# A change to a kernel

A Trainium2 kernel in Tile for eight cores. Each change is traced through the code before it is run; then its result is given, and at the end why.

## The inputs

From the reference program:

~~~python
kernel_name = 'mk_sandwich_d1_jaxref_r4_9863d5'
~~~

The reference program's inputs, by name, type and shape, before any split over the cores:

~~~text
L0_attn_hidden_states: bfloat16 [2, 2048, 1024]
L0_attn_w_qkv: bfloat16 [1536, 1024]
L0_attn_b_qkv: bfloat16 [1536]
L0_attn_w_dense: bfloat16 [1024, 1024]
L0_attn_b_dense: bfloat16 [1024]
L0_ffn_W_base: bfloat16 [1024, 1024]
L0_ffn_b_base: bfloat16 [1024]
L0_ffn_W_router: bfloat16 [8, 1024]
L0_ffn_A: bfloat16 [8, 16, 1024]
L0_ffn_B: bfloat16 [8, 1024, 16]
~~~

## The kernel

This version passes the check below. Parts that the changes do not touch are left out, as marked.

~~~python
import functools
import itertools
import numpy as np
import ml_dtypes
from concourse import mybir
import concourse.bass as bass
from concourse.masks import make_identity
ACT = mybir.ActivationFunctionType
ALU = mybir.AluOpType
F32 = mybir.dt.float32
BF = mybir.dt.bfloat16
# ... lines 12 to 18 stand in the diff
        "L0_attn_hidden_states": ("core_a", None, None),
        "L0_attn_w_qkv": (None, ALL8),
        "L0_attn_w_dense": (None, ("core_a", "core_b")),
        "L0_ffn_W_base": (None, ALL8),
        "L0_ffn_W_router": (None, ALL8),
# ... lines 24 to 49 left out
def kernel(tc, ins, outs):
# ... lines 51 to 70 left out
    with (
        tc.tile_pool(name="const", bufs=1) as cst,
        tc.tile_pool(name="wts", bufs=1) as wts,
        tc.tile_pool(name="work", bufs=2) as wk,
        tc.tile_pool(name="pp", bufs=4) as ppool,
        tc.tile_pool(name="small", bufs=3) as sm,
        tc.tile_pool(name="psS", bufs=2, space=bass.MemoryType.PSUM) as psS,
        tc.tile_pool(name="psV", bufs=2, space=bass.MemoryType.PSUM) as psV,
        tc.tile_pool(name="psO", bufs=1, space=bass.MemoryType.PSUM) as psO,
    ):
        WKV = wts.tile([128, 8, 512], BF, name="WKV")
# ... lines 82 to 88 left out
        with tc.collective(replica_groups=G, shared_outs=shared, sems=22) as cc:
            sems = list(cc.sems)
            def bcast(dst, src, pattern, acq):
                s = sems.pop(0)
                inc = cc.remote_dma_broadcast_einops(dst, src, remote_sem=s, repeat=pattern)
                cc.wait_inc(s, inc, acquire=[acq])
            warm_in = cst.tile([1, 8], F32, name="warm_in")
            ctab = cst.tile([128, 320], BF, name="ctab")
            ident, perm, cmask = ctab[:, 0:128], ctab[:, 128:256], ctab[:, 256:320]
# ... lines 98 to 136 left out
                nc.gpsimd.memset(iota8[:, e : e + 1], float(e))
            nc.gpsimd.memset(KGv[:, :, 0, :], 0.0)
            def banks(*tags):
                turn = itertools.cycle(tags)
                def get(dt_, n):
# ... lines 142 to 147 stand in the diff
                return wk.tile([128, 1288], BF, tag="stage", name="stage", bufs=3)[:, :n]
            order = tc.manual_schedule()
            order.__enter__()
            def warm(n):
                ps = psS.tile([128, 1024], F32, tag="S", name="warm")
                for _ in range(n):
                    nc.tensor.matmul(ps[:, 0:320], lhsT=ident, rhs=ctab[:], start=True, stop=True)
            ptw = [None, None]
            for e in (1, 0):
                ptw[e] = psS.tile([128, 1024], F32, tag="S", name="ptw")[:].bitcast(BF)[:, 0:1024]
                for n in range(8):
                    nc.tensor.transpose(ptw[e][:, n * 96 : n * 96 + 96], w_nat[:, 2 * n + e, :], ident[0:96, 0:96])
# ... lines 160 to 163 left out
            bcast(WKV[:], mkv, "R p c -> S p R c", WKV[:])
            mq = stage(1024)
            mqv = mq.rearrange("p (h b k d) -> p h b k d", h=2, b=4, k=4)
            for h in range(2):
# ... lines 168 to 171 left out
                bcast(wq, mq[:, h * 512 : h * 512 + 512], "R p c -> S p R c", wq)
# ... lines 173 to 184 left out
            pt = bank_a(BF, 1024)
# ... lines 186 to 199 left out
            def stats():
                return sm.tile([128, 2, 6], F32, tag="st", name="st")
            def moments(st):
                mv = sm.tile([128, 2], F32, tag="mv", name="mv")
                nc.vector.bn_aggr(out=mv[:], in_=st[:].rearrange("p a b -> p (a b)"))
                return mv[:, 0:1], rstd_of(mv)
# ... lines 206 to 223 left out
            class Rope:
                def __init__(self, dst3, ps, bias_cols, nblk, t, act):
                    self.dst3, self.ps, self.nblk, self.t = dst3, ps, nblk, t
                    self.qb = wk.tile([128, 512], BF, tag="qb", name="qb")[:, : 128 * nblk]
                    if act:
                        for b in range(nblk):
                            blk = slice(b * 128, b * 128 + 128)
# ... lines 231 to 233 left out
                    else:
                        nc.vector.tensor_tensor(
                            out=self.blocks(self.qb),
                            in0=self.blocks(ps),
                            in1=bias_cols.unsqueeze(2).broadcast_to([128, nblk, 128]),
                            op=ALU.add,
# ... lines 240 to 242 left out
                def turn(self):
                    nblk = self.nblk
                    nc.tensor.matmul(self.ps, lhsT=perm, rhs=self.qb, start=True, stop=True)
                    t1 = wk.tile([128, 512], BF, tag="t1", name="t1")[:, : 128 * nblk]
                    t2 = wk.tile([128, 512], BF, tag="t2", name="t2")[:, : 128 * nblk]
                    cos = rope[:, self.t, 0].unsqueeze(1).broadcast_to([128, nblk, 128])
                    sin = rope[:, self.t, 1].unsqueeze(1).broadcast_to([128, nblk, 128])
                    nc.vector.tensor_tensor(out=self.blocks(t1), in0=self.blocks(self.qb), in1=cos, op=ALU.mult)
                    nc.vector.tensor_tensor(out=self.blocks(t2), in0=self.blocks(self.ps), in1=sin, op=ALU.mult)
                    four = lambda a: a.rearrange("p (b j q) -> p b j q", b=nblk, j=2)
                    nc.vector.tensor_tensor(out=self.dst3, in0=four(t1), in1=four(t2), op=ALU.add)
            VGf = VG[:, :, :, :].rearrange("r b p f -> (r b) p f")
            src_dv, src_sp = [], []
            for r in range(4):
                for eng, c, b4, dst in ((nc.vector, c_dv, b4_dv, src_dv), (nc.sync, c_sp, b4_sp, src_sp)):
                    if r == 0:
                        dst.append(eng.snap((b4 + c) * 9 + 1))
                    else:
                        dst.append(eng.snap((b4 + (c + r) % 4) * 9 + (c + r) // 4))
            is3 = nc.sync.snap((c_sp + 1) // 4)
            row3 = nc.sync.snap((b4_sp + 3) * 9)
            xnT, Kd, Vd = [], {}, {}
# ... lines 265 to 284 stand in the diff
                for h in range(2):
                    for k in range(8):
                        nc.tensor.matmul(
                            bank[:, h * 128 : h * 128 + 128],
                            lhsT=WKV[:, k, h * 128 : h * 128 + 128],
                            rhs=xT[:, k, :],
# ... lines 291 to 297 stand in the diff
                    turn = Rope(kdst3, bank[:, 0:256], biasT[:, 8:10], 2, t, act)
                vps = ps(F32, 256) if act else bank[:, 256:512]
# ... lines 300 to 308 stand in the diff
                    turn = Rope(kdst3, bank[:, 0:256], biasT[:, 8:10], 2, t, act)
                kdst = KGv[:, :, 1 + 2 * t : 3 + 2 * t, :].rearrange("p r b f -> p r (b f)")
                ksend = lambda: bcast(kdst, kown[:].rearrange("p j h q -> p (j h q)"), "R p f -> S p R f", kdst)
                if act:
                    ksend()
                vown = wk.tile([128, 8, 33], BF, tag="vown", name="vown")
                nc.gpsimd.memset(vown[:, :, 32:33], 1.0)
                vsrc = vps.rearrange("p (k d) -> p k d", k=8)
                if act:
# ... lines 318 to 329 stand in the diff
                vd = wts.tile([128, 2, 2, 264], BF, name="Vd%d" % t)
                for r in range(4):
                    nc.vector.tensor_copy(out=kd[:, :, :, r, :], in_=KG[:, bass.ds(src_dv[r] + 2 * t, 2)])
                    nc.sync.dma_start(
                        out=vd[(r % 2) * 64 : (r % 2) * 64 + 64, :, r // 2, :],
                        in_=VGf[bass.ds(src_sp[r] + 2 * t, 2)].rearrange("b p f -> p b f"),
                    )
                for i in range(2):
                    Kd[2 * t + i] = kd[:, i]
                    Vd[2 * t + i] = vd[:, i]
                if t < 2:
                    nc.vector.tensor_copy(
                        out=KX[:, :, t, :],
                        in_=KG[:, bass.ds((b4_dv + 3) * 9 + 2 + 2 * t, 1)].rearrange("p b h k -> p (b h) k"),
                    )
                todo = (
                    ((VX56[0:64], row3 + is3 * 2), (VX56[64:128], row3 + 2), (VX7[0:64], row3 + 2)),
                    ((VX7[64:128], row3 + is3 * 4),),
                )
                for dst, off in todo[t] if t < 2 else ():
                    nc.sync.dma_start(out=dst, in_=VGf[bass.ds(off, 1)].rearrange("b p f -> (b p) f"))
# ... lines 351 to 353 left out
            def load_tail():
                wd_nat = nat["wd_nat"] = wts.tile([128, 8, 2, 64], BF, name="wd_nat")
                h2_sp = nc.sync.snap(pid_sp % 2)
                wdv = w_dense[:, :].rearrange("(n p) (k h d) -> h p n k d", p=128, k=2, h=2)
                for k in range(2):
                    nc.sync.dma_start(
                        out=wd_nat[:, :, k, :], in_=wdv[bass.ds(h2_sp, 1), :, :, k].rearrange("h p n d -> (h p) n d")
                    )
                wb_nat = nat["wb_nat"] = wts.tile([128, 8, 128], BF, name="wb_nat")
                nc.sync.dma_start(out=wb_nat[:], in_=W_base[:, :].rearrange("(n p) d -> p n d", p=128))
                a_nat = nat["a_nat"] = wts.tile([128, 128], BF, name="a_nat")
                nc.sync.dma_start(out=a_nat[:], in_=A_in[:, :, :].rearrange("e r d -> (e r) d"))
                r_nat = nat["r_nat"] = wts.tile([8, 128], BF, name="r_nat")
                nc.sync.dma_start(out=r_nat[:], in_=W_router[:, :])
                bb_nat = nat["bb_nat"] = wts.tile([128, 8, 16], BF, name="bb_nat")
                nc.sync.dma_start(out=bb_nat[:], in_=B_in[:, :, :].rearrange("e o r -> o e r"))
                nc.sync.dma_start(out=bd_b[:], in_=b_dense[:].rearrange("(o f) -> o f", o=1).broadcast_to([128, 1024]))
                nc.sync.dma_start(out=bb_b[:], in_=b_base[:].rearrange("(o f) -> o f", o=1).broadcast_to([128, 1024]))
            def tail_weights(ps):
                yield ("gap", 4)
                wd_nat, wb_nat, a_nat, r_nat, bb_nat = (nat[k] for k in ("wd_nat", "wb_nat", "a_nat", "r_nat", "bb_nat"))
                md = stage(1024)
                pt = ps(BF, 1024)
                for n in range(8):
                    nc.tensor.transpose(
                        pt[:, n * 128 : n * 128 + 128], wd_nat[:, n].rearrange("p k d -> p (k d)"), ident
                    )
                nc.vector.tensor_copy(out=md, in_=pt)
                yield 0.5
                bcast(WD[:], md, "R p f -> S p R f", WD[:])
                yield ("gap", 1)
                mf = stage(1288)
                pt = ps(BF, 1024)
                for n in range(8):
                    nc.tensor.transpose(pt[:, n * 128 : n * 128 + 128], wb_nat[:, n], ident)
                nc.vector.tensor_copy(out=mf[:, 0:1024], in_=pt)
                yield 0.5
                yield ("gap", 1)
                pt = ps(BF, 1024)
                nc.tensor.transpose(pt[:, 0:128], a_nat[:], ident)
                nc.tensor.transpose(pt[:, 128:136], r_nat[:], ident[0:8, 0:8])
                nc.tensor.transpose(pt[:, 136:264], bb_nat[:].rearrange("p e r -> p (e r)"), ident)
                nc.vector.tensor_copy(out=mf[:, 1024:1288], in_=pt[:, 0:264])
                yield 0.2
                bcast(WF[:], mf, "R p f -> S p R f", WF[:])
# ... lines 399 to 409 stand in the diff
                    c0 = (h * 4 + blk) * 128
                    for k in range(8):
                        nc.tensor.matmul(
                            bank[:, blk * 128 : blk * 128 + 128],
                            lhsT=WQ[:, k, c0 : c0 + 128],
                            rhs=xnT[t][:, k, :],
# ... lines 416 to 427 stand in the diff
            def attention(slots, maxima=None):
                todo = []
                step = 0
                def flush(upto):
                    while todo and todo[0][0] <= upto:
                        todo.pop(0)[1]()
                for j in slots:
                    t, jj = j // 2, j % 2
                    if jj == 0:
                        ctxT[t] = wk.tile([128, 8, 128], BF, tag="ctxT", name="ctxT", bufs=4)
                    yield ("slot", j)
                    mrow = maxima(j) if maxima is not None else None
                    for u in range(2):
                        tiles = [(j, 0), (j, 1)] + [(i, a) for i in range(max(0, j - 3), j) for a in range(2)]
                        if j == 5 or j == 7:
                            tiles.append("x")
                        if j == 6:
                            tiles.append("x6")
                        grp = Group(j, u, len(tiles))
                        diag = None
                        for n, tl in enumerate(tiles):
                            if tl == "x6" and mrow is None:
                                part = (PX[u][64:128], VX56[64:128])
                            else:
                                part = scores(j, u, tl, mrow)
                                step += 1
                            last = n == len(tiles) - 1
                            if n == 0:
                                diag = part
                            else:
                                todo.append((step + 2, functools.partial(grp.weigh, *part)))
                            if last:
                                todo.append((step + 2, functools.partial(grp.weigh, *diag)))
                                todo.append((step + 2, grp.normalise))
                                todo.append((step + 4, grp.transpose))
                            flush(step)
                            yield None
                flush(step + 9)
            def scores(j, u, tl, mrow):
                t, jj = j // 2, j % 2
# ... lines 468 to 473 stand in the diff
                    krows = slice(64, 128)
                last = mrow is None
                for h in range(2):
                    for bk in range(2):
                        r = 2 * u + bk
                        rows = slice(32 * r, 32 * r + 32)
                        o = S[:, bk * 512 + h * 256 : bk * 512 + h * 256 + 256]
                        rhs = q[rows, jj, h].rearrange("p b q -> p (b q)")
                        if tl == "x" and j == 5 or tl == "x6":
                            mine = slice(64, 128) if tl == "x6" else slice(0, 64)
                            nc.tensor.matmul(o[mine], lhsT=KX[rows, h, 0, :], rhs=rhs, start=True, stop=last)
                            if mrow is None:
                                rhs6 = QT[3][rows, 0, h].rearrange("p b q -> p (b q)")
                                nc.tensor.matmul(o[64:128], lhsT=KX[rows, h, 0, :], rhs=rhs6, start=True, stop=True)
                        elif tl == "x":
                            nc.tensor.matmul(
                                o, lhsT=KX[rows, h].rearrange("p n k -> p (n k)"), rhs=rhs, start=True, stop=last
                            )
                        else:
                            i, a = tl
                            lk = Kd[i][rows, h, 2 * a : 2 * a + 2, :].rearrange("p r k -> p (r k)")
                            nc.tensor.matmul(o, lhsT=lk, rhs=rhs, start=True, stop=last)
                        if mrow is not None:
                            for p in range(2):
                                g = bk * 4 + h * 2 + p
                                nc.tensor.matmul(
                                    S[krows, g * 128 : g * 128 + 128],
                                    lhsT=SEL[0][:, g, krows],
                                    rhs=mrow[u][:],
# ... lines 503 to 534 left out
            class Group:
# ... lines 536 to 538 left out
                def weigh(self, P, V):
# ... lines 540 to 542 left out
                    for h in range(2):
                        for bk in range(2):
                            kv = 4 * h + 2 * self.u + bk
                            for p in range(2):
                                c0 = bk * 512 + h * 256 + p * 128
                                nc.tensor.matmul(
                                    self.acc[:, h * 4 + bk * 2 + p, :],
                                    lhsT=P[:, c0 : c0 + 128],
                                    rhs=V[:, kv * 33 : kv * 33 + 33],
# ... lines 552 to 563 left out
                def transpose(self):
                    t, jj = self.j // 2, self.j % 2
                    pt = self.bank[:, 264:392].bitcast(BF)
                    cf = self.cn[:].rearrange("p g d -> p (g d)")
                    for h in range(2):
                        nc.tensor.transpose(pt[:, h * 128 : h * 128 + 128], cf[:, h * 128 : h * 128 + 128], ident)
                    dst = ctxT[t][:].rearrange("p (h u e) t -> p u h e t", h=2, u=2)[:, self.u]
                    nc.vector.tensor_copy(
# ... lines 572 to 578 stand in the diff
                for u in range(2):
                    mneg = sm.tile([128, 8], F32, tag="mneg", name="mneg")
                    for bk in range(2):
                        rows = slice(32 * (2 * u + bk), 32 * (2 * u + bk) + 32)
                        for h in range(2):
                            for p in range(2):
                                g = bk * 4 + h * 2 + p
                                lq = QT[t][rows, jj, h, 2 * p : 2 * p + 2, :].rearrange("p e q -> p (e q)")
                                S = psS.tile([128, 1024], F32, tag="S", name="S")
                                win = list(range(max(0, j - 3), j + 1))
                                for n, i in enumerate(win):
                                    o = S[:, n * 256 : n * 256 + 256]
# ... lines 591 to 593 left out
                                    if i == j:
                                        nc.tensor.matmul(
                                            o[:, 0:64], lhsT=ident, rhs=cmask, start=False, stop=True, skip_group_check=True
                                        )
                                m2 = sm.tile([128, 2], F32, tag="m2", name="m2")
                                nc.vector.tensor_reduce(
                                    out=m2[:, 0:1], in_=S[:, 0 : 256 * len(win)], axis=mybir.AxisListType.X, op=ALU.max
                                )
                                if j >= 5:
                                    n0, vm = {5: (1, VMX[:, 0:64]), 6: (1, VMX[:, 64:128]), 7: (2, VMX[:, 128:256])}[j]
                                    o = bank_a(F32, 64 * n0)
# ... lines 605 to 615 left out
                    pt = bank_b(BF, 128)
# ... lines 617 to 621 left out
            def route(hp):
                lg = sm.tile([128, 136], F32, tag="lg", name="lg", bufs=2)
                nc.vector.tensor_copy(out=lg[:], in_=hp)
                mx = sm.tile([128, 8], F32, tag="mx", name="mx")
                ix = sm.tile([128, 8], mybir.dt.uint32, tag="ix", name="ix")
                nc.vector.max_with_indices(mx[:], ix[:], lg[:, 128:136])
                df = sm.tile([128, 1], F32, tag="df", name="df")
                nc.vector.tensor_tensor(out=df[:], in0=mx[:, 1:2], in1=mx[:, 0:1], op=ALU.subtract)
                ee = sm.tile([128, 1], F32, tag="ee", name="ee")
                nc.gpsimd.tensor_tensor(out=ee[:], in0=euler[:], in1=df[:], op=ALU.pow)
                ixf = sm.tile([128, 2], F32, tag="ixf", name="ixf")
                nc.vector.tensor_copy(out=ixf[:], in_=ix[:, 0:2])
                yield ("gap", 2)
                ep = sm.tile([128, 1], F32, tag="ep", name="ep")
                nc.vector.tensor_scalar(out=ep[:], in0=ee[:], scalar1=1.0, scalar2=0.5, op0=ALU.add, op1=ALU.mult)
                ww = sm.tile([128, 2], F32, tag="ww", name="ww")
                nc.vector.reciprocal(out=ww[:, 0:1], in_=ep[:])
                nc.vector.tensor_tensor(out=ww[:, 1:2], in0=ww[:, 0:1], in1=ee[:], op=ALU.mult)
                g1 = sm.tile([128, 8], F32, tag="g1", name="g1")
                g2 = sm.tile([128, 8], F32, tag="g2", name="g2")
                for g, n in ((g1, 0), (g2, 1)):
                    nc.vector.tensor_scalar(
                        out=g[:], in0=iota8[:], scalar1=ixf[:, n : n + 1], scalar2=ww[:, n : n + 1],
                        op0=ALU.is_equal, op1=ALU.mult,
                    )
                nc.vector.tensor_tensor(out=g1[:], in0=g1[:], in1=g2[:], op=ALU.add)
                hw = sm.tile([128, 128], BF, tag="hw", name="hw", bufs=2)
                nc.vector.tensor_tensor(
                    out=hw[:].rearrange("p (e r) -> p e r", e=8),
                    in0=lg[:, 0:128].rearrange("p (e r) -> p e r", e=8),
                    in1=g1[:].unsqueeze(2).broadcast_to([128, 8, 16]),
                    op=ALU.mult,
                )
                return hw
            def post(t, fin, ps_):
                y = wk.tile([128, 1024], BF, tag="y", name="y")
                st = stats()
                for n in range(2):
                    ps = ps_(F32, 512)
# ... lines 661 to 667 stand in the diff
                mr = moments(st)
                yield ("gap", 2)
                yn = wk.tile([128, 1024], BF, tag="yn", name="yn")
                scaled(yn[:], y[:], mr)
                x1 = wk.tile([128, 1024], BF, tag="x1", name="x1")
                nc.vector.tensor_tensor(out=x1[:], in0=yn[:], in1=xt[:, t, :], op=ALU.add)
                yield ("gap", 1)
                st = stats()
                for n in range(2):
                    nc.vector.bn_stats(out=st[:, n, :], in_=x1[:, half(n)])
                mr = moments(st)
                yield ("gap", 3)
                xn = wk.tile([128, 1024], BF, tag="xn", name="xn")
                scaled(xn[:], x1[:], mr)
                yield ("gap", 2)
                xT = wk.tile([128, 8, 128], BF, tag="x1T", name="x1T")
                transposed(xT[:], xn[:], ps_(BF, 1024))
                yield 0.5
                yield ("gap", 2)
                hp = ps_(F32, 136)
# ... lines 688 to 700 stand in the diff
                    ps = ps_(F32, 512)
# ... lines 702 to 708 stand in the diff
                    yield 0.22
                    yield ("gap", 1)
                mr = moments(st)
                yield ("gap", 2)
                yn = wk.tile([128, 1024], BF, tag="yn", name="yn")
                scaled(yn[:], y2[:], mr)
                fin.append(wk.tile([128, 1024], BF, tag="fin", name="fin"))
                nc.vector.tensor_tensor(out=fin[0][:], in0=yn[:], in1=x1[:], op=ALU.add)
            def post_last(t, fin, between):
                ps_all = banks("acc", "acc")
                def shift_of(mr):
                    b = sm.tile([128, 1], F32, tag="shift", name="shift")
                    nc.vector.tensor_scalar(
                        out=b[:], in0=mr[0], scalar1=mr[1][:], scalar2=-1.0, op0=ALU.mult, op1=ALU.mult
                    )
                    return b
                S = psS.tile([128, 1024], F32, tag="S", name="S")
                st = stats()
                for n in range(2):
                    for k in range(8):
                        nc.tensor.matmul(S[:, half(n)], lhsT=ctxT[t][:, k, :], rhs=WD[:, k, half(n)], start=(k == 0), stop=False)
                    nc.tensor.matmul(S[:, half(n)], lhsT=ones1[:], rhs=bd_b[0:1, half(n)], start=False, stop=True)
                    nc.vector.bn_stats(out=st[:, n, :], in_=S[:, half(n)])
                    yield 1.9
                warm(14)
                mr = moments(st)
                z = wk.tile([128, 1024], BF, tag="y", name="y")
                st = stats()
# ... lines 737 to 742 left out
                mr = moments(st)
                warm(14)
                yield 1.9
                xn = wk.tile([128, 1024], BF, tag="xn", name="xn")
# ... lines 747 to 750 left out
                hp = ps_all(F32, 136)
                for k in range(8):
                    nc.tensor.matmul(hp, lhsT=xT[:, k, :], rhs=WF[:, k, 1024:1160], start=(k == 0), stop=(k == 7))
                S = psS.tile([128, 1024], F32, tag="S", name="S")
# ... lines 755 to 758 left out
                hw = yield from route(hp)
# ... lines 760 to 762 left out
                pt = ps_all(BF, 128)
                nc.tensor.transpose(pt, hw[:], ident)
                hwT = sm.tile([128, 128], BF, tag="hwT", name="hwT", bufs=2)
                nc.vector.tensor_copy(out=hwT[:], in_=pt)
                st = stats()
                for n in range(2):
                    nc.tensor.matmul(
                        S[:, half(n)], lhsT=hwT[:], rhs=WF[:, 4 * n : 4 * n + 4, 1160:1288], start=False, stop=True
                    )
                    nc.vector.bn_stats(out=st[:, n, :], in_=S[:, half(n)])
                mr = moments(st)
                b2 = shift_of(mr)
                yn = wk.tile([128, 1024], BF, tag="yn", name="yn")
                f = wk.tile([128, 1024], BF, tag="fin", name="fin")
                nc.scalar.activation(
                    out=yn[:, half(1)], in_=S[:, half(1)], func=ACT.Identity, scale=mr[1][:], bias=b2[:]
                )
                nc.vector.scalar_tensor_tensor(
                    out=yn[:, half(0)], in0=S[:, half(0)], scalar=mr[1][:], in1=x1[:, half(0)], op0=ALU.mult, op1=ALU.add
                )
                nc.vector.tensor_scalar(out=f[:, half(0)], in0=yn[:, half(0)], scalar1=b2[:], scalar2=None, op0=ALU.add)
                nc.vector.tensor_tensor(out=f[:, half(1)], in0=yn[:, half(1)], in1=x1[:, half(1)], op=ALU.add)
                fin.append(f)
            def store(t):
                for b in range(2):
                    ov = out[b].rearrange("(j c i) f -> j c i f", c=4, i=64)
                    for jj in range(2):
                        nc.sync.dma_start(
# ... lines 791 to 797 stand in the diff
                bcast(OB[t][:, :, :], fin[0][:], "R p f -> S R p f", OB[t][:, :, :])
                store(t)
            def finish_last(t, between):
                fin = []
                yield from post_last(t, fin, between)
                for n in range(2):
                    bcast(OL[n][:, :, :], fin[0][:, half(n)], "R p f -> S R p f", OL[n][:, :, :])
                for n in range(2):
                    for b in range(2):
                        ov = out[b].rearrange("(j c i) f -> j c i f", c=4, i=64)
                        for jj in range(2):
                            (nc.sync if jj else nc.scalar).dma_start(
                                out=ov[2 * t + jj, :, :, half(n)], in_=OL[n][4 * b : 4 * b + 4, jj * 64 : jj * 64 + 64, :]
                            )
            def drain(g):
                for _ in g:
                    pass
            class Thread:
                def __init__(self, *parts):
                    self.parts, self.sleep = list(parts), 0
                def advance(self, keep=0):
                    while len(self.parts) > keep:
                        try:
                            got = next(self.parts[0])
                        except StopIteration:
                            self.parts.pop(0)
                            continue
                        if isinstance(got, tuple):
                            self.sleep = got[1]
# ... lines 827 to 889 stand in the diff
                    th.sleep -= 1
                for th in threads:
                    while credit > 0 and th.sleep <= 0:
                        cost = th.advance()
# ... lines 894 to 899 stand in the diff
                nc.vector.tensor_reduce(out=rr[:, 0:1], in_=recf, axis=mybir.AxisListType.X, op=ALU.min)
                nc.vector.tensor_reduce(out=rr[:, 1:2], in_=recf, axis=mybir.AxisListType.X, op=ALU.max)
                bad = sm.tile([128, 2], BF, tag="bad", name="bad")
                nc.vector.tensor_scalar(
# ... lines 904 to 908 left out
                fps = bank_a(F32, 2)
                nc.tensor.matmul(fps, lhsT=onesb[:], rhs=bad[:], start=True, stop=True)
                fl = sm.tile([128, 16], BF, tag="fl", name="fl")
                nc.gpsimd.memset(fl[:], 0.0)
                nc.vector.tensor_copy(out=fl[:, 0:2], in_=fps)
                bcast(FL[:], fl[:], "R p f -> S p R f", FL[:])
                fsum = sm.tile([128, 1], F32, tag="fsum", name="fsum")
                nc.vector.tensor_reduce(
                    out=fsum[:], in_=FL[:].rearrange("p r f -> p (r f)"), axis=mybir.AxisListType.X, op=ALU.add
                )
                flag = sm.tile([128, 1], mybir.dt.int32, tag="flag", name="flag")
                nc.vector.tensor_copy(out=flag[:], in_=fsum[:])
# ... lines 921 to 927 stand in the diff
                        try:
                            next(th)
                        except StopIteration:
                            tail.remove(th)
                    else:
                        for _ in range(3):
                            th.advance()
                        if not th.parts:
                            tail.remove(th)
# ... lines 937 to 939 left out
            with tc.If(unsafe > 0):
                SEL[0] = stage(1024)[0:16, :].rearrange("p (g m) -> p g m", g=8)
                nc.sync.dma_start(out=SEL[0], in_=sel_dram[:, :, :])
# ... lines 943 to 945 left out
                for i in range(8):
                    pt = bank_a(BF, 256)
                    for a in range(2):
                        nc.tensor.transpose(pt[0:1, a * 128 : a * 128 + 128], Vd[i][:, a, 32:33], ident)
                    nc.vector.tensor_scalar(
                        out=VM[i], in0=pt[0:1, :], scalar1=-1.0, scalar2=1e30, op0=ALU.add, op1=ALU.mult
                    )
                pt = bank_a(BF, 256)
                for n, vx in enumerate((VX56, VX7)):
                    nc.tensor.transpose(pt[0:1, n * 128 : n * 128 + 128], vx[:, 32:33], ident)
                nc.vector.tensor_scalar(
                    out=VMX, in0=pt[0:1, :], scalar1=-1.0, scalar2=1e30, op0=ALU.add, op1=ALU.mult
                )
                again, total = sems.pop(0), 0
# ... lines 960 to 966 stand in the diff
                cc.wait_inc(again, total, acquire=[o[:] for o in OB])
                for t in range(4):
                    store(t)
~~~

## The check

Each version is built for the chip and then run in the instruction-level simulator with its race detector on. The run must end, and the outputs must be finite and agree with the reference within bounds. A version can fail by a data race, a semaphore race, a deadlock, NaN or inf, wrong values, a read of memory that it has not written, or a refusal by the build. The simulator fills memory that was never written with NaN and refuses most reads of bytes that still belong to an earlier tile. Tile gives a tile its slot at its first write; tiles of one tag take their slots in the order in which the code first writes them, while other ready work may be reordered; a deadlock over slots is found when the kernel is built.

## Change 1, to the kernel above

~~~diff
--- before.py
+++ after.py
@@ -12,7 +12,8 @@
 ALL8 = ("core_a", "core_b", "hbm")
 EPS = 1e-5
 SM_SCALE = 1.0 / 32.0
-PACE = 0.42
+PACE = 0.55
+WARM = 0.16
 SAFE_LO, SAFE_HI = 1e-25, 1e25
 def input_shard_spec():
     return {
@@ -142,6 +143,7 @@
                     tag = next(turn)
                     t_ = (psV if tag == "acc" else psO).tile([128, 512], F32, tag=tag, name="p_" + tag)
                     return t_[:].bitcast(dt_)[:, :n] if dt_ != F32 else t_[:, :n]
+                get.skip = lambda: next(turn)
                 return get
             bank_a, bank_b, bank_all = banks("oA"), banks("oB"), banks("oA", "oB", "acc", "acc")
             def stage(n):
@@ -265,20 +267,23 @@
             KX = wts.tile([128, 2, 2, 64], BF, name="KX")
             VX56 = wts.tile([128, 264], BF, name="VX56")
             VX7 = wts.tile([128, 264], BF, name="VX7")
-            def norm_x(t, ps, act=False):
+            pend = []
+            def settle():
+                while pend:
+                    pend.pop(0)()
+            def norm_stats(t):
                 st = stats()
                 for n in range(2):
                     nc.vector.bn_stats(out=st[:, n, :], in_=xt[:, t, half(n)])
-                mr = moments(st)
-                yield ("gap", 2)
+                return moments(st)
+            def norm_scale(t, mr):
                 xn = wk.tile([128, 1024], BF, tag="xn", name="xn")
                 scaled(xn[:], xt[:, t, :], mr)
-                yield ("gap", 1)
+                return xn
+            def norm_turn(t, xn, ps, act=False):
                 xT = wts.tile([128, 8, 128], BF, name="xnT%d" % t)
                 transposed(xT[:], xn[:], ps(BF, 1024), act)
                 xnT.append(xT)
-                yield 0.5
-                yield ("gap", 1)
             def piece(t, ps, act=False):
                 xT = xnT[t]
                 bank = ps(F32, 512)
@@ -291,7 +296,7 @@
                             start=(k == 0),
                             stop=(k == 7),
                         )
-                    yield 0.44
+                    yield 0.53
                 kown = wk.tile([128, 2, 2, 64], BF, tag="kown", name="kown")
                 kdst3 = kown[:].rearrange("p j h q -> p h j q")
                 if act:
@@ -300,9 +305,9 @@
                 for k in range(8):
                     nc.tensor.matmul(vps, lhsT=xT[:, k, :], rhs=WKV[:, k, 256:512], start=(k == 0), stop=False)
                     if k == 3:
-                        yield 0.44
                         if act:
                             turn.turn()
+                        yield 0.53
                 nc.tensor.matmul(vps, lhsT=ones1[:], rhs=bv[:], start=False, stop=True)
                 yield 0.6
                 if not act:
@@ -318,12 +323,17 @@
                     nc.scalar.copy(out=vown[:, :, 0:32], in_=vsrc)
                 else:
                     nc.vector.tensor_copy(out=vown[:, :, 0:32], in_=vsrc)
-                    yield ("gap", 1)
-                    turn.turn()
-                    ksend()
-                    yield 0.11
                 vdst = VG[:, 1 + 2 * t : 3 + 2 * t, :, :].rearrange("r b p f -> r (b p) f")
-                bcast(vdst, vown[:].rearrange("p k d -> p (k d)"), "R p f -> S R p f", vdst)
+                def rest():
+                    if not act:
+                        turn.turn()
+                        ksend()
+                    bcast(vdst, vown[:].rearrange("p k d -> p (k d)"), "R p f -> S R p f", vdst)
+                    sent.add(t)
+                if act:
+                    rest()
+                else:
+                    pend.append(rest)
                 return kown
             def gather(t):
                 kd = wts.tile([128, 2, 2, 4, 64], BF, name="Kd%d" % t)
@@ -399,11 +409,6 @@
                 yield ("gap", 6)
                 sent.add("weights")
             QT = [wts.tile([128, 2, 2, 4, 64], BF, name="QT%d" % t) for t in range(4)]
-            def project_q(t, ps, act=False):
-                while len(xnT) <= t:
-                    yield ("gap", 1)
-                for h in range(2):
-                    yield from project_half(t, h, ps, act)
             def project_half(t, h, ps, act=False):
                 bank = ps(F32, 512)
                 for blk in range(4):
@@ -416,12 +421,11 @@
                             start=(k == 0),
                             stop=(k == 7),
                         )
-                    yield 0.44
+                    if blk == 1:
+                        settle()
+                    yield 0.53
                 turn = Rope(QT[t][:, :, h].rearrange("p j b q -> p b j q"), bank, biasT[:, 4 * h : 4 * h + 4], 4, t, act)
-                yield ("gap", 1)
-                turn.turn()
-                yield 0.22
-                yield ("gap", 1)
+                pend.append(turn.turn)
             PX = [wts.tile([128, 1024], BF, name="PX%d" % u) for u in range(2)]
             REC = wts.tile([128, 16, 8], F32, name="REC")
             ctxT = {}
@@ -468,6 +472,10 @@
                 q = QT[t]
                 S = psS.tile([128, 1024], F32, tag="S", name="S")
                 krows = slice(0, 128)
+                if mrow is None and spent[0] < WARM:
+                    n = int((WARM - spent[0]) * 1950)
+                    nc.tensor.matmul(S[:, 0:n], lhsT=ident, rhs=WKV[:, 0, 0:n], start=True, stop=True)
+                spent[0] = 0.0
                 if mrow is not None and tl == "x" and j == 5:
                     krows = slice(0, 64)
                 elif tl == "x6":
@@ -572,7 +580,7 @@
                         out=dst[:, :, :, jj * 64 : jj * 64 + 64], in_=pt.rearrange("p (h e q) -> p h e q", h=2, e=2)
                     )
                     done.add((self.j, self.u))
-            done, SEL = set(), [None]
+            done, SEL, spent, sent = set(), [None], [0.0], set()
             def row_maxima(j):
                 t, jj = j // 2, j % 2
                 out_ = []
@@ -661,7 +669,7 @@
                     for k in range(8):
                         nc.tensor.matmul(ps, lhsT=ctxT[t][:, k, :], rhs=WD[:, k, half(n)], start=(k == 0), stop=(k == 7))
                         if k % 2:
-                            yield 0.44
+                            yield 0.53
                     nc.vector.tensor_tensor(out=y[:, half(n)], in0=ps, in1=bd_b[:, half(n)], op=ALU.add)
                     nc.vector.bn_stats(out=st[:, n, :], in_=y[:, half(n)])
                     yield ("gap", 1)
@@ -688,13 +696,8 @@
                 for k in range(8):
                     nc.tensor.matmul(hp, lhsT=xT[:, k, :], rhs=WF[:, k, 1024:1160], start=(k == 0), stop=(k == 7))
                 yield 0.5
-                hw = yield from route(hp)
-                yield ("gap", 2)
-                pt = ps_(BF, 128)
-                nc.tensor.transpose(pt, hw[:], ident)
-                hwT = sm.tile([128, 128], BF, tag="hwT", name="hwT", bufs=2)
-                nc.vector.tensor_copy(out=hwT[:], in_=pt)
-                yield ("gap", 1)
+                gate = route(hp)
+                next(gate)
                 y2 = wk.tile([128, 1024], BF, tag="y", name="y")
                 st = stats()
                 for n in range(2):
@@ -702,7 +705,17 @@
                     for k in range(8):
                         nc.tensor.matmul(ps, lhsT=xT[:, k, :], rhs=WF[:, k, half(n)], start=(k == 0), stop=False)
                         if k % 2:
-                            yield 0.44
+                            yield 0.53
+                        if n == 0 and k == 5:
+                            hw = run(gate)
+                    if n == 0:
+                        yield ("gap", 1)
+                        pt = ps_(BF, 128)
+                        nc.tensor.transpose(pt, hw[:], ident)
+                        hwT = sm.tile([128, 128], BF, tag="hwT", name="hwT", bufs=2)
+                        nc.vector.tensor_copy(out=hwT[:], in_=pt)
+                        ps_.skip()
+                        yield ("gap", 2)
                     nc.tensor.matmul(ps, lhsT=hwT[:], rhs=WF[:, 4 * n : 4 * n + 4, 1160:1288], start=False, stop=True)
                     nc.vector.tensor_tensor(out=y2[:, half(n)], in0=ps, in1=bb_b[:, half(n)], op=ALU.add)
                     nc.vector.bn_stats(out=st[:, n, :], in_=y2[:, half(n)])
@@ -791,7 +804,7 @@
                             out=ov[2 * t + jj], in_=OB[t][4 * b : 4 * b + 4, jj * 64 : jj * 64 + 64, :]
                         )
             def finish(t, ps):
-                while "weights" not in sent or not {(2 * t + jj, u) for jj in range(2) for u in range(2)} <= done:
+                while not {(2 * t + jj, u) for jj in range(2) for u in range(2)} <= done:
                     yield ("gap", 1)
                 fin = []
                 yield from post(t, fin, ps)
@@ -827,63 +840,62 @@
                             return None
                         return got
                     return None
-            def kv(t, ps):
-                yield from norm_x(t, ps)
-                yield from piece(t, ps)
-                sent.add(t)
-            def gathers(ts):
-                for t in ts:
+            def gathers():
+                yield ("gap", 2)
+                gather(1)
+                for t in (2, 3):
                     while t not in sent:
                         yield ("gap", 1)
-                    yield ("gap", 6)
+                    yield ("gap", 7)
                     gather(t)
-                    yield 0.05
-            sent = set()
+                    yield 0.01
             def run(g):
                 while True:
                     try:
                         next(g)
                     except StopIteration as stop:
                         return stop.value
+            def early(ps):
+                for t in (2, 3):
+                    mr = norm_stats(t)
+                    yield from project_half(t - 1, 0, ps)
+                    xn = norm_scale(t, mr)
+                    yield from project_half(t - 1, 1, ps)
+                    yield ("gap", 1)
+                    norm_turn(t, xn, ps)
+                    settle()
+                    yield 0.75
+                    yield ("gap", 2)
+                    yield from piece(t, ps)
+                    if t == 2:
+                        continue
+                for h in range(2):
+                    yield from project_half(3, h, ps)
+                yield ("gap", 1)
+                settle()
+                yield ("gap", 1)
+                yield from tail_weights(ps)
             warm(8)
-            run(norm_x(0, bank_all, True))
-            n1 = norm_x(1, bank_all, True)
-            next(n1)
+            norm_turn(0, norm_scale(0, norm_stats(0)), bank_all, True)
             kown0 = run(piece(0, bank_all, True))
-            run(n1)
-            run(piece(1, bank_all, True))
             behind(kown0[0:1, 0, 0, 0:1], xt[0:1, 2, 0:1], xt[64:65, 2, 0:1], rope[0:1, 2, 0, 0:1])
             load_x(2, 4)
             load_rope(2, 4)
-            warm(6)
-            h0, h1 = (project_half(0, h, bank_all, True) for h in range(2))
-            for _ in range(5):
-                next(h0)
-            for _ in range(4):
-                next(h1)
-            run(h0)
-            run(h1)
             gather(0)
-            def first_gather():
-                load_tail()
-                yield ("gap", 2)
-                gather(1)
-                yield 0.05
-            thread_a = Thread(project_q(1, bank_a), project_q(2, bank_a), project_q(3, bank_a), finish(1, bank_a))
-            thread_b = Thread(
-                kv(2, bank_b), kv(3, bank_b), tail_weights(bank_b), finish(0, bank_b), finish(2, bank_b)
-            )
-            thread_c = Thread(first_gather(), gathers((2,)), gathers((3,)))
-            threads = (thread_a, thread_b, thread_c)
-            left = {2: ((thread_a, 3), (thread_c, 2)), 4: ((thread_b, 4), (thread_a, 2), (thread_c, 1)), 5: ((thread_b, 3), (thread_a, 1)), 6: ((thread_c, 0),)}
-            credit, forced = 0.0, []
+            run(project_half(0, 0, bank_all, True))
+            run(project_half(0, 1, bank_all, True))
+            mr1 = norm_stats(1)
+            settle()
+            norm_turn(1, norm_scale(1, mr1), bank_all, True)
+            run(piece(1, bank_all, True))
+            load_tail()
+            bank_ab = banks("oA", "oB")
+            thread_a = Thread(early(bank_ab), finish(0, bank_ab), finish(1, bank_ab), finish(2, bank_ab))
+            thread_c = Thread(gathers())
+            threads = (thread_a, thread_c)
+            credit = 0.0
             for got in attention(range(8)):
                 if got is not None:
-                    for th, n in left.get(got[1], ()):
-                        while len(th.parts) > n:
-                            forced.append((got[1], threads.index(th)))
-                            th.sleep = 0
-                            th.advance(n)
                     continue
                 credit = min(credit + PACE, 1.0)
                 for th in threads:
@@ -894,6 +906,7 @@
                         if cost is None:
                             break
                         credit -= cost
+                        spent[0] += cost
             def check_range():
                 rr = sm.tile([128, 2], F32, tag="rr", name="rr")
                 recf = REC[:].rearrange("p n g -> p (n g)")
@@ -921,7 +934,7 @@
                 flags.append(flag)
             flags = []
             last = finish_last(3, check_range)
-            tail = [last, thread_a, thread_b]
+            tail = [last, thread_a]
             while tail:
                 for th in list(tail):
                     if th is last:
@@ -960,7 +973,7 @@
                 for t in range(4):
                     drain(attention((2 * t, 2 * t + 1), row_maxima))
                     fin = []
-                    drain(post(t, fin, bank_a))
+                    drain(post(t, fin, bank_ab))
                     total += cc.remote_dma_broadcast_einops(
                         OB[t][:, :, :], fin[0][:], remote_sem=again, repeat="R p f -> S R p f"
                     )
~~~

### Trace

1. Hunks in order.
   - `PACE` becomes 0.55 and `WARM` is new. `get.skip` advances a bank cycle by one tag.
   - `norm_x` splits into `norm_stats`, `norm_scale`, `norm_turn`. `pend`/`settle` hold deferred rotations.
   - `project_half` and, without `act`, `piece` defer `turn.turn()`, and `piece` then also its K/V broadcasts. `project_q` goes.
   - `scores` adds a warm-up matmul into `S[:, 0:n]`.
   - `done, SEL, spent, sent` are created together.
   - `post` overlaps `route` with the base matmuls. `finish` drops its "weights" test.
   - The opening order is new. One thread `early` plus three `finish` runs on `bank_ab`, `gathers` is the other, and the forcing table `left` is gone.
   - Fewer tail threads; the fallback uses `bank_ab`.

2. New names. `run` is defined before any `post` is advanced. `sent` exists before `rest` runs. `skip` exists on every `get`, so `ps_.skip()` works for `bank_ab`. `spent` precedes every trip of `scores`. Nothing printed still needs `thread_b` or `project_q`.

3. Opening bank order with `bank_all` = oA, oB, acc, acc. `norm_turn(0)` takes oA; `piece(0)` takes oB and acc. `project_half(0,0)` takes acc and defers its turn. `project_half(0,1)` takes oA, and its `if blk == 1: settle()` finishes the acc turn. The bare `settle()` finishes oA. `norm_turn(1)` takes oB; `piece(1)` takes acc, acc. No tag with a deferred access comes round early.

4. `kown0` is written by the turn at `k == 3`, before `behind` reads it. `xnT` gets its entries in order 0, 1, 2, 3. `gather(0)` reads rows 1 and 2 or the zero row; every core sends those in `piece(0)`, ahead of its own `gather(0)`, so no cross-core cycle forms.

5. Does a deferred rotation in `early` collide with a one-buffer bank? Draws on `bank_ab`: project(1,0) oA, project(1,1) oB, `norm_turn(2)` oA, `piece(2)` oB. The oA turn is settled in project(1,1) at blk 1, before `norm_turn(2)`. The oB turn is settled before `piece(2)`. `rest` for piece 2 (oB) is settled in project(2,0) on oA, before project(2,1) draws oB. The pattern repeats for t=3, and the final `settle()` precedes `tail_weights`. At most one `qb` is pending when the next is written, against bufs=2. Closed.

6. With forcing removed, are `QT` and `Kd` traced before their slots? Slot step counts are 4, 8, 12, 16, 16, 18, 18, 18, so slot 2 follows tick 12, slot 4 tick 40, slot 6 tick 74, and the end is tick 110.
   - Ticks 1 to 7: credit 0.55 pays two 0.53 yields on tick 1, then one per tick. At tick 8 `early` yields gap 1 with credit 0.16 left; thread_c takes gap 2.
   - Tick 9: `norm_turn(2)` and `settle()` complete `QT[1]`. Tick 10: thread_a takes gap 2 and thread_c runs `gather(1)`. Both come before slot 2.

7. Middle part. `piece(2)` spans ticks 12 to 14. Its `rest` runs at tick 16, adding 2 to `sent`. Tick 22: thread_c sees it and sleeps 7. Tick 23: `QT[2]` is complete. Tick 30: piece 3's `rest`. Tick 36: thread_a yields gap 1 with positive credit, so `gather(2)` runs, four ticks before slot 4. Tick 37: `QT[3]` complete, before slot 5's `rhs6` reads it after tick 56. Tick 43: `gather(3)`. The closest margin is two ticks, at `gather(1)`.

8. Weights for `finish`: `tail_weights` is inside `early`, ahead of `finish(0)` in the same thread, ending at tick 50. The sequence replaces the deleted test, and `finish_last` starts after tick 110.

9. Warm-up matmul. `spent` is 0 or 0.01 or at least 0.2, so n is about 312 or 292, never 0, and inside bank 0. `WKV[:, 0, 0:n]` is written, bf16 and 512 wide. Later matmuls with `start=True` overwrite those columns on all 128 partitions; slot 5's "x" writes 0:64 and 64:128 separately. Is this a row-tile collision in bank 0? The Trainium skill's PSUM page warns of different row tiles writing one bank at once. The warm-up spans all four row groups, so it shares the row group of the score matmul after it; matmuls complete in program order. The `vps` group already follows K=128 matmuls by `ones1` on one row in the same bank.

10. `post` on `bank_ab`. Draws before it: 8 + 2 + 3 = 13, so it begins at oB: n0 oB, n1 oA, transpose oB, `hp` oA, base n0 oB, `pt` oA, skip, base n1 oA. `next(gate)` copies `hp` before `pt` reuses oA, and `pt` is copied to `hwT` before n1 writes oA. `run(gate)` defines `hw` at k=5, ahead of the transpose. Eight draws, so every post repeats this.

11. The open danger: `check_range` draws `bank_a`, that is oA, while `finish(2)` now also uses oA, where it formerly used oB. An open oA tile at that call would deadlock. One post takes 31 ticks: finish(0) runs 50 to 81, and finish(1) is at its last gap at tick 110. In the tail, `last` advances once per round and thread_a three times.
    - Round 1: finish(1) ends, post(2) n0 through k=5. Round 2: k=7, gap, n1 k=1 (oA open). Round 3: k=3, 5, 7 (oA open). Round 4: oA read by the add, then gaps.
    - `last` yields after n0, n1, and `warm(14)`, then in `route`. Work after `route` is its fifth advance, in round 5, with oA free.

12. The line calling `between` is left out. After `route` it is safe, and at a sixth or seventh advance oA is also free. Only a call in advances 2, 3 or 4 that needs oA would meet an open tile; no printed line puts it there.

13. Work tags in the tail: `y`, `x1`, `yn` and `lg` each have two holders at most, post(2) and `last`, against two buffers. Semaphore pops are unchanged in number and identical on all cores. The fallback drains `attention` before `post`, so `bank_ab` meets no open `bank_a` tile.

14. No printed line yields a fault. The riskiest access is oA shared by `check_range` and `finish(2)`; by the round count it is closed by the add reading `ps` in round 4. The next is `gather(1)`, closed at tick 10 of 12. The forecast is a pass, with a slot deadlock as the main alternative.

Verdict before the run: it passes the check (chance of passing: 73 in 100).

### Result

The version passed the check.

## Why change 1 passed

A near version deadlocked:

~~~text
concourse.bass_interp.DeadlockException: Deadlock detected!
Tile p_oA_4119 (needed by I-4120, InstMatmult from kernel.py::713) is waiting for a slot of tag 'oA' of pool 'psO' (bufs=1); all of that tag's slots are held by p_oA_4098.
Tile m2_6062 (needed by I-6063, InstTensorReduce from kernel.py::606) is waiting for a slot of tag 'm2' (without tag= or offset=, a tile's tag is its name) of pool 'small' (bufs=3); all of that tag's slots are held by m2_6008, m2_6026, m2_6044.
[cut]
~~~

From that version to this one:

~~~diff
--- before.py
+++ after.py
@@ -144,4 +144,5 @@
                     t_ = (psV if tag == "acc" else psO).tile([128, 512], F32, tag=tag, name="p_" + tag)
                     return t_[:].bitcast(dt_)[:, :n] if dt_ != F32 else t_[:, :n]
+                get.skip = lambda: next(turn)
                 return get
             bank_a, bank_b, bank_all = banks("oA"), banks("oB"), banks("oA", "oB", "acc", "acc")
@@ -714,5 +715,5 @@
                         hwT = sm.tile([128, 128], BF, tag="hwT", name="hwT", bufs=2)
                         nc.vector.tensor_copy(out=hwT[:], in_=pt)
-                        ps_(BF, 128)
+                        ps_.skip()
                         yield ("gap", 2)
                     nc.tensor.matmul(ps, lhsT=hwT[:], rhs=WF[:, 4 * n : 4 * n + 4, 1160:1288], start=False, stop=True)
@@ -973,5 +974,5 @@
                     drain(attention((2 * t, 2 * t + 1), row_maxima))
                     fin = []
-                    drain(post(t, fin, bank_a))
+                    drain(post(t, fin, bank_ab))
                     total += cc.remote_dma_broadcast_einops(
                         OB[t][:, :, :], fin[0][:], remote_sem=again, repeat="R p f -> S R p f"
~~~

The riskiest spot is the rewritten `post`. The base accumulator `ps` for n=0 stays open, `stop=False`, until the `hwT` matmul. Meanwhile `pt = ps_(BF, 128)` needs a second bank, and `hwT` is copied from `pt`. Each oA/oB tag has one slot (`psO`, `bufs=1`), so `ps_` must alternate between two tags. `bank_ab` does: in every `post`, `ps` takes oB and `pt` takes oA, already freed because `next(gate)` copied `hp`.

The near version gave the fallback `drain(post(t, fin, bank_a))`, a cycle of oA alone. There `pt` waits for the slot of `ps`, and `ps` is released only after a matmul that reads `hwT`.

The message fits. Tile p_oA_4119, wanted by an InstMatmult at kernel.py::713 (the transpose, one line above the `hwT = sm.tile` that the near version has at line 714), waits on p_oA_4098. The 20 ids between equal the 8 base matmuls plus the 12 tiles and instructions left in `route`, with nothing interleaved. `m2` exists only in `row_maxima`, which only the fallback calls; its wait likely follows from the stuck first one. Before the change `pt` was finished ahead of `ps`, so one bank sufficed.

The rule is in the code and the message: a one-slot tag cannot hold two tiles when releasing the first needs the second. Tile found this while building, so no program reached a chip.

The trace in hindsight. The forecast was right. Step 10 decided it: its draw order, oB for base n0 and oA for `pt` with `hp` already copied, keeps the two tiles apart, and "every post repeats this" covers the fallback. Step 13 gave the fallback only "meets no open `bank_a` tile" and never said that one bank would now deadlock inside `post`; step 14 ranked `check_range` first.

Step 12 is false in "advances 2, 3 or 4": by step 11's rounds, oA is open only at the third and fourth advances. Before the second, post(2) holds only oB.

The tick counts recount as given. Steps 11 and 12 depended on the left-out call of `between`; the pass settles that no oA deadlock arises there.

To carry over. When a generator is reordered so that one PSUM tile stays open while another is drawn, walk the bank cycle for every caller, the conditional fallback included: a single-tag, one-buffer cycle that sufficed before may now wait on itself.
